# A change to a kernel

A Trainium2 kernel in Tile. Each change is traced through the code before it is run; then its result is given, and at the end why.

## The inputs

From the reference program:

~~~python
kernel_name = 'mk_prb_d2_jaxref_r8_d4d57d'
~~~

The reference program's inputs, by name, type and shape:

~~~text
L0_attn_X: float32 [8, 256, 128]
L0_attn_ln_g: float32 [128]
L0_attn_ln_b: float32 [128]
L0_attn_W_up1: float32 [256, 128]
L0_attn_conv_w: float32 [256, 1, 4]
L0_attn_conv_b: float32 [256]
L0_attn_W_ll: float32 [288, 256]
L0_attn_b_ll: float32 [288]
L0_attn_A_log: float32 [256, 16]
L0_attn_W_up2: float32 [256, 128]
L0_attn_W_down: float32 [128, 256]
L0_attn_b_down: float32 [128]
L0_ffn_Wr: float32 [128, 8]
L0_ffn_W1: float32 [8, 128, 512]
L0_ffn_b1: float32 [8, 512]
L0_ffn_W2: float32 [8, 512, 128]
L0_ffn_b2: float32 [8, 128]
L1_attn_Wq: float32 [8, 16, 16]
L1_attn_Wk: float32 [8, 16, 16]
L1_attn_Wv: float32 [8, 16, 16]
L1_attn_W1: float32 [128, 128]
L1_attn_W2: float32 [128, 128]
L1_attn_gn_w: float32 [128]
L1_attn_gn_b: float32 [128]
L1_ffn_Wr: float32 [128, 16]
L1_ffn_br: float32 [16]
L1_ffn_W1: float32 [16, 128, 512]
L1_ffn_b1: float32 [16, 512]
L1_ffn_W2: float32 [16, 512, 128]
L1_ffn_b2: float32 [16, 128]
~~~

## The kernel

This version passes the check below. Parts that the changes do not touch are left out, as marked.

~~~python
from contextlib import ExitStack
import concourse.bass as bass
import concourse.tile as tile
from concourse import mybir
from concourse.masks import make_identity
from concourse._compat import with_exitstack
F32 = mybir.dt.float32
I32 = mybir.dt.int32
BF16 = mybir.dt.bfloat16
AF = mybir.ActivationFunctionType
ALU = mybir.AluOpType
AX = mybir.AxisListType
PSUM = bass.MemoryType.PSUM
P = 128
NB = 8
L = 256
NT = NB * L
NC = NT // P
DM = 128
D = 256
ND = D // P
N = 16
K = 4
E0 = 8
CAP = 512
NS = CAP // P
LO = 32
HI = CAP // LO
DI = 512
NH = DI // P
E1 = 16
HEADS = 8
HD = DM // HEADS
EPS = 1e-5
BLK = 512
NBLK = NT // BLK
NG = 4
# ... lines 38 to 43 stand in the diff
WB = DI + NH * DM + NH
@with_exitstack
def block_kernel(ctx: ExitStack, tc: tile.TileContext, a: dict, out: bass.AP):
    nc = tc.nc
    def bc(ap, axis, n):
        shape = list(ap.shape)
        shape.insert(axis, n)
        return ap.unsqueeze(axis).to_broadcast(shape)
    const = ctx.enter_context(tc.tile_pool(name="const", bufs=1))
    dram = ctx.enter_context(tc.tile_pool(name="dram", bufs=1, space=bass.MemoryType.DRAM))
    xn_d = dram.tile([NT, DM + E0], F32, name="xn_d")
    acc_d = dram.tile([NT, DM], F32, name="acc_d")
    xs_d = dram.tile([T1 * P, ROW1], F32, name="xs_d")
    C_d = dram.tile([NB, N * L], F32, name="C_d")
    y_d = dram.tile([2 * NT + T1 * P, DM], F32, name="y_d")
    ident = const.tile([P, P], F32, name="ident")
    make_identity(nc, ident)
    ones = const.tile([P, P], F32, name="ones")
    nc.gpsimd.memset(ones, 1.0)
    triu = const.tile([P, P], F32, name="triu")
    nc.gpsimd.affine_select(
        out=triu, in_=ones, compare_op=ALU.is_gt, fill=0.0, base=0,
        pattern=[[1, P]], channel_multiplier=-1,
    )
    eye = const.tile([P, BK], F32, name="eye")
    nc.vector.tensor_reduce(
        eye, ident.rearrange("p (r j) -> p j r", j=BK), AX.X, ALU.add
# ... lines 71 to 75 left out
    eps_t = const.tile([P, 1], F32, name="eps_t")
    nc.gpsimd.memset(eps_t, EPS)
    iota_i = const.tile([P, P], I32, name="iota_i")
    nc.gpsimd.iota(iota_i, pattern=[[1, P]], base=0, channel_multiplier=0)
# ... lines 80 to 82 left out
    nc.gpsimd.iota(tok_i[:, 0, :], pattern=[[0, NC]], base=0, channel_multiplier=NC)
    nc.gpsimd.iota(tok_i[:, 1, :], pattern=[[1, NC]], base=0, channel_multiplier=0)
    tok_f = const.tile([P, 2, NC], F32, name="tok_f")
    nc.vector.tensor_copy(tok_f, tok_i)
    runs = const.tile([P, E0, NC], F32, name="runs")
# ... lines 88 to 95 left out
    nc.gpsimd.iota(free_i, pattern=[[P, T1]], base=2 * NT, channel_multiplier=1)
# ... lines 97 to 99 left out
    nc.gpsimd.iota(rev_i, pattern=[[-1, E1]], base=E1, channel_multiplier=0)
    rev_f = const.tile([P, E1], F32, name="rev_f")
    nc.vector.tensor_copy(rev_f, rev_i)
    def load(name, shape, src=None, pool=const):
        t = pool.tile(shape, F32, name=name + "_sb")
        tf = t.rearrange("p a b -> p (a b)") if src is not None and len(src.shape) < len(shape) else t
        nc.sync.dma_start(tf, a[name] if src is None else src)
        return t
    mid = ctx.enter_context(tc.tile_pool(name="mid", bufs=1))
    ypr = mid.tile([P, NC, DM], F32, name="ypr")
    def order(i, j):
        tc.add_manual_dep(
            i.ins, j.ins.name,
            mybir.DependencyInfo(mybir.DependencyClass.NoSync, mybir.DependencyReason.DATA),
            reason="order",
        )
    def after_all(i, *groups):
        for g in groups:
            for j in g:
                tc.add_manual_dep(
                    i.ins, j.ins.name,
                    mybir.DependencyInfo(mybir.DependencyClass.Sync, mybir.DependencyReason.DATA),
                    reason="rows by index",
                )
    with ExitStack() as l0:
        ET = mybir.EngineType
        l0.enter_context(tc.manual_schedule(engines={ET.PE, ET.Activation, ET.DVE, ET.Pool}))
        main = l0.enter_context(tc.tile_pool(name="main", bufs=1))
        ps_u = l0.enter_context(tc.tile_pool(name="ps_u", bufs=2, space=PSUM))
        ps_y = l0.enter_context(tc.tile_pool(name="ps_y", bufs=1, space=PSUM))
        ps_m = l0.enter_context(tc.tile_pool(name="ps_m", bufs=2, space=PSUM))
        py = ps_y.tile([P, 2, 2 * L], F32, name="py")
        pyv = py[:, :, 0:L].rearrange("p i (d l) -> p i d l", d=ND)
# ... lines 133 to 144 stand in the diff
        wcv = main.tile([P, K, D], F32, name="wcv")
        An = main.tile([P, ND, N], F32, name="An")
        rA = main.tile([P, ND, N], F32, name="rA")
        def load0(*args):
            return load(*args, pool=main)
        x = main.tile([P, NC, DM], F32, name="x", tag="c8")
# ... lines 151 to 177 stand in the diff
        for j in range(2):
            nc.sync.dma_start(
                wdown[j * BK : (j + 1) * BK],
                a["wdown"].rearrange("(c i p) e -> p c i e", p=BK, i=2),
            )
        b2x = load0("b2x", [P, NB, DM])
# ... lines 184 to 265 stand in the diff
                            pu, wcv[:, k, dc * P : (dc + 1) * P], XnT[:, 2 * q + h, k : k + L],
# ... lines 267 to 306 stand in the diff
                nc.scalar.activation(z[:, dc, :], pd, AF.Abs, bias=bll_d[:, dc : dc + 1])
# ... lines 308 to 340 stand in the diff
                        nc.tensor.transpose(
                            px[:, c, kc * P : (kc + 1) * P],
                            xq[:, kc, (2 * i + c) * P : (2 * i + c + 1) * P], ident,
                        )
                b = 2 * q + i
# ... lines 346 to 358 stand in the diff
        XgT = {}
        idx = main.tile([P, E0, NS], I32, name="idx")
        gs = main.tile([P, E0, NS], F32, name="gs")
        GT = main.tile([P, P], F32, name="GT")
        tab1 = py[:, 1, L:]
        jl = tab1[:, 0:P].rearrange("p (e c) -> p e c", c=NC)
        jh = tab1[:, P:].rearrange("p (e c) -> p e c", c=NC)
        tok = tab[:, 64 : 64 + 2 * NC].rearrange("p (k c) -> p k c", k=2)
        def small(name, dt=F32, **kw):
            return main.tile([P, E0, NC], dt, name=name, **kw)
        def search():
            for i in range(30 // SB):
                nc.vector.tensor_tensor(
                    cand, bc(thr, 1, NK), bc(bits[:, i, :], 2, E0), ALU.bitwise_or
                )
                ge = main.tile([P, NK, E0, NC], BF16, name=f"ge{i}", tag="ge")
                nc.vector.tensor_tensor(
                    ge, bc(sc, 1, NK), bc(cand.bitcast(F32), 3, NC), ALU.is_ge
                )
                cp = main.tile([P, NK, E0], BF16, name=f"cp{i}", tag="cp", bufs=2)
                with nc.allow_low_precision(reason="whole numbers up to 16"):
                    nc.vector.tensor_reduce(cp, ge, AX.X, ALU.add)
                yield
                pc = bank(f"pc{i}", [P, NK, E0])
                nc.tensor.matmul(
# ... lines 384 to 386 left out
                keep = main.tile([P, NK, E0], I32, name=f"keep{i}", tag="keep", bufs=2)
                nc.vector.tensor_scalar(keep, pc, CAP - 0.5, None, ALU.is_ge)
                m = main.tile([P, E0], I32, name=f"m{i}", tag="m", bufs=2)
                with nc.allow_low_precision(reason="whole numbers up to 7"):
                    nc.vector.tensor_reduce(m, keep.rearrange("p k e -> p e k"), AX.X, ALU.add)
                nc.vector.scalar_tensor_tensor(
                    thr, m, 30 - SB * (i + 1), thr, ALU.logical_shift_left, ALU.bitwise_or
                )
            def before(v, inc, tag):
                pp = bank(f"pp_{tag}", [P, E0, NC])
# ... lines 397 to 400 left out
            def runs_before(v, tag):
                inc = small(f"inc_{tag}", tag="inc")
                nc.vector.tensor_tensor_scan(
                    inc.rearrange("p e c -> p (e c)"), runs.rearrange("p e c -> p (e c)"),
                    v.rearrange("p e c -> p (e c)"), 0.0, ALU.mult, ALU.add,
# ... lines 406 to 408 left out
            thr_b = bc(thr.bitcast(F32), 2, NC)
            gt = small("gt")
            nc.vector.tensor_tensor(gt, sc, thr_b, ALU.is_gt)
            eq = small("eq", tag="eq")
            nc.vector.tensor_tensor(eq, sc, thr_b, ALU.is_equal)
            cgt = main.tile([P, E0], F32, name="cgt")
            nc.vector.tensor_reduce(cgt, gt, AX.X, ALU.add)
            inc = runs_before(eq, "eq")
            yield
            pc = bank("pcg", [P, E0])
            nc.tensor.matmul(pc, ones, cgt, start=True, stop=True)
            pe = before(eq, inc, "eq")
            room = main.tile([P, E0], F32, name="room")
            nc.vector.tensor_scalar(room, pc, -1.0, float(CAP), ALU.mult, ALU.add)
            fit = small("fit", tag="fit")
            nc.vector.tensor_tensor(fit, pe, bc(room, 2, NC), ALU.is_lt)
# ... lines 425 to 427 left out
            G = main.tile([P, 2, NB, E0], F32, name="G")
            nc.vector.tensor_mul(
                G.rearrange("p j b e -> p e b j"), gt.rearrange("p e (b j) -> p e b j", j=2),
                sc.rearrange("p e (b j) -> p e b j", j=2),
            )
            slot = small("slot")
            nc.vector.tensor_scalar(slot, gt, -4096.0, 4096.0, ALU.mult, ALU.add)
            yield
            pp = before(gt, inc, "sel")
            nc.vector.tensor_add(slot, slot, pp)
            pg = bank("pG", [P, P])
            nc.tensor.transpose(pg, G.rearrange("p j b e -> p (j b e)"), ident)
            nc.scalar.copy(GT, pg)
            yield
# ... lines 442 to 449 left out
        def select(e):
            ol = main.tile([P, NC, LO], BF16, name=f"ol{e}", tag="ol")
            nc.vector.tensor_tensor(
                ol, bc(iota_f[:, 0:LO], 1, NC), bc(jl[:, e, :], 2, LO), ALU.is_equal
            )
            oh = main.tile([P, NC, HI], F32, name=f"oh{e}", tag="oh")
            nc.vector.tensor_tensor(
                oh, bc(iota_f[:, 0:HI], 1, NC), bc(jh[:, e, :], 2, HI), ALU.is_equal
            )
            rr = main.tile([P, NC, 2, HI], BF16, name=f"rr{e}", tag="rr")
            for k in range(2):
                nc.vector.tensor_mul(rr[:, :, k, :], oh, bc(tok[:, k, :], 2, HI))
            yield
            pi = bank(f"pi{e}", [LO, 2, HI])
# ... lines 464 to 468 left out
            tk = main.tile([P, 2, NS], I32, name=f"tk{e}", tag="tk", bufs=2)
            for g in range(P // LO):
                nc.scalar.copy(tk[g * LO : (g + 1) * LO], pi[:, :, g * NS : (g + 1) * NS])
            yield
            nc.gpsimd.tensor_add(idx[:, e, :], tk[:, 0, :], tk[:, 1, :])
            yield
            xg = main.tile([P, NS, DM + E0], F32, name=f"xg{e}", tag="xg", bufs=2)
            for s in range(NS):
# ... lines 477 to 480 left out
                if s % 2:
                    yield
            yield
            pt = bank(f"pxg{e}", [P, CAP])
            for s in range(NS):
                nc.tensor.transpose(pt[:, s * P : (s + 1) * P], xg[:, s, 0:DM], ident)
            if e % 4 == 0:
                XgT[e // 4] = main.tile(
                    [P, 4, CAP], F32, name=f"XgT{e // 4}", tag=("a8", "b8")[e // 4]
                )
            nc.scalar.copy(XgT[e // 4][:, e % 4, :], pt)
            nc.scalar.copy(gs[:, e, :], xg[:, :, DM + e])
            yield
        added = []
        def scatter(e, s, oc):
            i = nc.gpsimd.indirect_dma_start(
                out=acc_d,
                out_offset=bass.IndirectOffsetOnAxis(ap=idx[:, e, s : s + 1], axis=0),
                in_=oc, in_offset=None, compute_op=ALU.add,
            )
            if s:
                tc.declare_no_dep(
                    i.ins, group=f"added{e}", reason="an expert's rows are all different"
                )
            after_all(i, acc0, added[4 * (e - 1) : 4 * e] if e else [])
            tc.add_to_no_dep_group(f"added{e}", i.ins)
            added.append(i)
        def experts():
            w12 = {}
            def weights(e):
                w1 = main.tile([P, DI], F32, name=f"w1_{e}", tag="w1", bufs=2)
                nc.sync.dma_start(w1, a["w1_0"][e])
                w2 = main.tile([P, NH, DM], F32, name=f"w2_{e}", tag="w2", bufs=2)
# ... lines 514 to 517 left out
            for e in range(E0):
                if e + 1 < E0:
                    weights(e + 1)
                w1, w2 = w12[e]
                ht = main.tile([P, NH, CAP], F32, name=f"ht{e}", tag=("c8", "d8")[e % 2])
                for half in range(2):
                    ph = {}
                    for hc in (2 * half, 2 * half + 1):
                        ph[hc] = bank(f"ph{e}_{hc}", [P, CAP])
                        nc.tensor.matmul(
                            ph[hc], w1[:, hc * P : (hc + 1) * P], XgT[e // 4][:, e % 4, :],
                            start=True, stop=True,
                        )
                    for hc in ph:
                        nc.scalar.activation(
                            ht[:, hc, :], ph[hc], AF.Gelu, bias=b1_0[:, e, hc : hc + 1]
                        )
                    if half == 0:
                        if late is not None:
                            scatter(*late)
                            late = None
                        yield "hidden"
                exp_and_ln()
                yield
                for s in range(NS):
                    po = bank(f"po{e}_{s}", [P, DM])
# ... lines 544 to 548 left out
                    oc = main.tile([P, DM], F32, name=f"oc{e}_{s}", tag="oc", bufs=4)
                    nc.scalar.activation(oc, po, AF.Copy, scale=gs[:, e, s : s + 1])
                    if late is not None:
                        scatter(*late)
                    late = e, s, oc
                    yield
            scatter(*late)
            yield
        units = [(b, g, dc) for b in range(NB) for g in range(N // NG) for dc in range(ND)]
        PER = len(units) // NB
        Bd, Cb, pys, U, ab, hh = {}, {}, {}, {}, {}, {}
        def spread_c(b, g):
            t = main.tile([P, NG, L], F32, name=f"Cb{b}_{g}", tag="Cb", bufs=3)
            nc.sync.dma_start(
                t.rearrange("p n l -> p (n l)"),
                C_d[b, g * NG * L : (g + 1) * NG * L].partition_broadcast(P),
            )
            Cb[b, g] = t
        def spread_b(b, g):
            t = main.tile([P, 4, 2, BK], F32, name=f"Bd{b}_{g}", tag="Bd", bufs=3)
            j = 4 * (b % 2)
            for i in range(2):
                w = slice(2 * i, 2 * i + 2)
                nc.gpsimd.tensor_tensor(
                    t[:, w], eye.unsqueeze(1).unsqueeze(1).to_broadcast([P, 2, 2, BK]),
                    bc(BT[b // 2][:, j + 2 * i : j + 2 * i + 2, NG * g + 2 : NG * g + 4], 3, BK),
                    ALU.mult,
                )
            Bd[b, g] = t
        def x_times_b(k):
            b, g, dc = units[k]
            U[k] = ps_u.tile([P, NG, L], F32, name=f"u{k}", tag="u")
            for c in range(2):
                for half in range(2):
                    for r in range(2):
                        rows = slice(r * BK, (r + 1) * BK)
                        t0 = c * P + half * BK
                        nc.tensor.matmul(
                            U[k][:, 2 * r : 2 * r + 2, t0 : t0 + BK],
                            xT[b][r ^ half][rows, c, dc * P : (dc + 1) * P],
                            Bd[b, g][rows, 2 * c + half], start=True, stop=True,
                        )
        def decays(k):
            b, g, dc = units[k]
            ab[k] = main.tile([P, NG, L], F32, name=f"ab{k}", tag="ab", bufs=3)
            for n in range(NG):
                nc.scalar.activation(
                    ab[k][:, n, :], delta[b // 2][:, dc, (b % 2) * L : (b % 2 + 1) * L], AF.Exp,
                    scale=An[:, dc, g * NG + n : g * NG + n + 1],
                )
        def steps(k):
            hh[k] = main.tile([P, NG, L], F32, name=f"h{k}", tag="h", bufs=4)
            nc.vector.scalar_tensor_tensor(U[k], ab[k], -1.0, U[k], ALU.add, ALU.mult)
            nc.vector.memset(ab[k][:, :, 0:1], 0.0)
            hf, af, uf = (t.rearrange("p n l -> p (n l)") for t in (hh[k], ab[k], U[k]))
            return nc.vector.tensor_tensor_scan(hf, af, uf, 0.0, ALU.mult, ALU.add)
        def times_c(k, w):
            b, g, dc = units[k]
            nc.gpsimd.tensor_mul(hh[k][:, w], hh[k][:, w], Cb[b, g][:, w])
        def sums(k):
            b, g, dc = units[k]
            for n in range(NG):
                for i, j in ((0, 0), (1, 1), (0, 1), (1, 0)):
                    rows, cols = slice(i * BK, (i + 1) * BK), slice(j * BK, (j + 1) * BK)
                    nc.tensor.matmul(
                        pyv[cols, i, dc, :], dg[rows, dc, g * NG + n, :],
                        hh[k][rows, n, j * P : (j + 1) * P],
                        start=(g == 0 and dc == 0 and n == 0),
                        stop=(k % PER == PER - 1 and n == NG - 1),
                    )
        def gated(b):
            t = gate[b // 2][:, :, :, b % 2, :]
            nc.vector.tensor_mul(t, pyv, t)
        def down(b):
            po = [bank(f"pyo{b}_{j}", [P, DM]) for j in range(2)]
            for d in range(ND):
                for i in range(2):
                    for j in range(2):
                        rows = slice(j * BK, (j + 1) * BK)
                        nc.tensor.matmul(
                            po[j], gate[b // 2][rows, i, d, b % 2, :], wdown[rows, d, i, :],
                            start=(d == 0 and i == 0), stop=False,
                        )
            for j in range(2):
                rows = slice(j * BK, (j + 1) * BK)
# ... lines 634 to 668 stand in the diff
                nc.gpsimd.tensor_add(t, t, xn[:, 4 * h : 4 * h + 4, :])
                yield
                nc.gpsimd.tensor_add(t, t, bc(bdown, 1, 4))
# ... lines 672 to 693 stand in the diff
                sums(k - 2)
            if part == "hidden":
                next(work)
            if 1 <= k <= len(units):
                times_c(k - 1, slice(0, NG))
            if k + 2 < len(units):
                decays(k + 2)
                if dc == 0:
                    spread_c(*units[k + 2][0:2])
            if k + 4 < len(units) and dc == 0:
                spread_b(*units[k + 4][0:2])
            if k < len(units):
                if k >= PER + 4 and (k - 4) % PER == 0:
                    down((k - 4) // PER - 1)
            elif k == len(units) + 1:
                gated(NB - 1)
# ... lines 710 to 719 stand in the diff
                running.append(t)
                chosen += 1
            if k == 20:
                i = nc.sync.dma_start(xs_v[:, :, 0 : DM + 1], bc(zrow, 1, T1))
                after_all(i, [scanned])
                unused.append(i)
            if k == 40:
                with nc.allow_non_contiguous_dma(reason="one word of each row"):
                    unused.append(
                        nc.sync.dma_start(xs_v[:, :, DM + 1 :], free_i.bitcast(F32).unsqueeze(2))
                    )
        for _ in work:
            pass
        for t in running:
            for _ in t:
                pass
    l1 = ctx.enter_context(ExitStack())
    l1.enter_context(tc.manual_schedule(engines={ET.PE, ET.Activation, ET.DVE}))
    main = l1.enter_context(tc.tile_pool(name="main1", bufs=1))
    work = l1.enter_context(tc.tile_pool(name="work1", bufs=2))
    ps_a = l1.enter_context(tc.tile_pool(name="ps_a", bufs=6, space=PSUM))
    ps_r = l1.enter_context(tc.tile_pool(name="ps_r", bufs=2, space=PSUM))
    def bank1(name, shape):
        return ps_a.tile(shape, F32, name=name, tag="a")
    x1 = main.tile([P, NC, DM], F32, name="x1")
    accv = acc_d.rearrange("(p c) d -> p c d", p=P)
    quarter = [slice(4 * q, 4 * q + 4) for q in range(4)]
# ... lines 747 to 764 left out
    for k in range(2):
        nc.gpsimd.iota(
            xk[:, :, k, DM + 1].bitcast(I32), pattern=[[1, NC]], base=k * NT,
            channel_multiplier=NC,
        )
    xn = xk[:, :, 0, 0:DM]
    st = main.tile([P, NC, 6], F32, name="st1")
    mv = main.tile([P, NC, 2], F32, name="mv1")
    sd = main.tile([P, NC], F32, name="sd1")
    rs = main.tile([P, NC], F32, name="rs1")
    xnT = main.tile([P, NT], F32, name="xn1T")
# ... lines 776 to 778 left out
    nc.scalar.copy(wv, pw)
    nc.scalar.activation(sd[:, 0:1], eps_t, AF.Sqrt)
    pl = bank1("pl1", [P, NC, E1])
    def deviation(q):
# ... lines 783 to 786 left out
        for c in range(4 * q, 4 * q + 4):
            nc.vector.bn_aggr(mv[:, c, :], st[:, c, :])
        nc.scalar.activation(sd[:, qs], mv[:, qs, 1], AF.Sqrt, bias=eps_t)
    def normal(q):
        qs = quarter[q]
        nc.vector.reciprocal(rs[:, qs], sd[:, qs])
        pt = bank1(f"pt1_{q}", [P, BLK])
        for c in range(4 * q, 4 * q + 4):
            nc.vector.tensor_scalar(
                xn[:, c, :], x1[:, c, :], mv[:, c, 0:1], rs[:, c : c + 1],
                ALU.subtract, ALU.mult,
            )
        for j in range(4):
            nc.tensor.transpose(pt[:, j * P : (j + 1) * P], xn[:, 4 * q + j, :], ident)
        nc.scalar.copy(xnT[:, q * BLK : (q + 1) * BLK], pt)
    def logits(q):
        for c in range(4 * q, 4 * q + 4):
            nc.tensor.matmul(
                pl[:, c, :], xnT[:, c * P : (c + 1) * P], wr1, start=True, stop=True
# ... lines 806 to 814 left out
    exp_and_ln()
    decay = main.tile([P, HEADS, 3 * P], F32, name="decay_sb")
    last = nc.vector.tensor_copy(rs[:, 0:1], rs[:, 0:1])
    after_all(nc.sync.dma_start(decay, a["decay"]), [last])
    qk = {}
    def project_qk(q, g):
        for nm, w in (("q", wq[g]), ("k", wk[g])):
            t = main.tile([P, BLK], F32, name=f"{nm}T{g}_{q}", tag=f"{nm}T{g}", bufs=2)
            pq = bank1(f"p{nm}{g}_{q}", [P, BLK])
            nc.tensor.matmul(pq, w, xnT[:, q * BLK : (q + 1) * BLK], start=True, stop=True)
            nc.scalar.copy(t, pq)
            qk[q, nm, g] = t
    def project_v(q):
        pv = bank1(f"pv{q}", [P, 4, DM])
        for j in range(4):
            c = 4 * q + j
            nc.tensor.matmul(pv[:, j, :], xnT[:, c * P : (c + 1) * P], wv, start=True, stop=True)
        for g in range(2):
            nc.scalar.copy(
# ... lines 834 to 837 left out
    nc.vector.tensor_add(pr, pl, bc(br1, 1, NC))
    mx = main.tile([P, NC], F32, name="mx1")
    nc.vector.tensor_reduce(mx, pr, AX.X, ALU.max)
    nc.vector.tensor_sub(pr, pr, bc(mx, 2, E1))
    nc.scalar.activation(pr, pr, AF.Exp)
    for g in range(2):
        project_qk(0, g)
    sm = main.tile([P, NC], F32, name="sm1")
    nc.vector.tensor_reduce(sm, pr, AX.X, ALU.add)
    nc.vector.reciprocal(sm, sm)
    nc.vector.tensor_mul(pr, pr, bc(sm, 2, E1))
    sg = main.tile([P, NT], F32, name="sg")
    for q in range(NBLK):
        pg = bank1(f"pgl{q}", [P, BLK])
        nc.tensor.matmul(pg, w1a, xnT[:, q * BLK : (q + 1) * BLK], start=True, stop=True)
        nc.scalar.activation(sg[:, q * BLK : (q + 1) * BLK], pg, AF.Silu)
    nc.scalar.copy(xk[:, :, 1, 0:DM], xn)
    left = main.tile([P, NC, E1], F32, name="left")
    hits = []
    for k in range(2):
        src = left if k else pr
        g = xk[:, :, k, DM]
        nc.vector.tensor_reduce(g, src, AX.X, ALU.max)
        hit = main.tile([P, NC, E1], F32, name=f"hit{k}")
        nc.vector.tensor_tensor(hit, src, bc(g, 2, E1), ALU.is_equal)
        nc.vector.tensor_mul(hit, hit, bc(rev_f, 1, NC))
        nc.vector.tensor_reduce(mx, hit, AX.X, ALU.max)
        nc.vector.tensor_tensor(hit, bc(rev_f, 1, NC), bc(mx, 2, E1), ALU.is_equal)
# ... lines 866 to 871 left out
        for part in range(2):
# ... lines 873 to 892 left out
    def values(b, g, sts, pret):
        b0 = (b % 2) * L
        z = vz[(b // 2) % 2]
        for part in range(2):
            for i in range(4):
                cols = slice(part * 2 * P, (part + 2) * P if part == 0 else 3 * P)
# ... lines 899 to 903 left out
    def norm(q, pret):
        cols = slice(q * BLK, (q + 1) * BLK)
# ... lines 906 to 912 left out
        nc.scalar.activation(sq, pvar, AF.Sqrt, bias=eps_t)
# ... lines 914 to 954 left out
    first = scores(0, 0)
# ... lines 956 to 962 left out
    base = main.tile([P, E1], F32, name="base")
# ... lines 964 to 975 left out
    first = decayed(0, 0, first)
# ... lines 977 to 997 left out
    def gate_rows(q):
        pt = bank1(f"pgt{q}", [E1, BLK])
# ... lines 1000 to 1005 left out
    def rows(g):
# ... lines 1007 to 1010 left out
    def weights(t, after=None):
# ... lines 1012 to 1018 left out
    def tile_in(t):
        pt = bank1(f"pxt{t}", [P, P])
# ... lines 1021 to 1023 left out
    def tile_hidden(t):
# ... lines 1025 to 1031 left out
        for hc in range(NH):
            nc.scalar.activation(
                hids[t][:, hc, :], ph[:, hc, :], AF.Relu,
                bias=w[:, DI + NH * DM + hc : DI + NH * DM + hc + 1],
# ... lines 1036 to 1038 left out
        py = bank1(f"py1_{t}", [P, DM])
# ... lines 1040 to 1065 left out
    def group(i):
# ... lines 1067 to 1080 left out
        waiting.append((b, g, new, prets[q]))
    waiting = []
# ... lines 1083 to 1120 left out
    for q in range(4):
# ... lines 1122 to 1125 left out
        xq = x1[:, quarter[q], :]
# ... lines 1127 to 1166 left out
    w1, b1, w2 = np.asarray(w1), np.asarray(b1), np.asarray(w2)
    w2 = w2.reshape(E1, NH, P, DM).transpose(0, 2, 1, 3).reshape(E1, P, NH * DM)
# ... lines 1169 to 1171 left out
def _layout(i):
# ... lines 1173 to 1175 left out
    wll, bll = np.asarray(i["L0_attn_W_ll"]), np.asarray(i["L0_attn_b_ll"])
# ... lines 1177 to 1216 left out
def kernel(**inputs):
# ... lines 1218 to 1221 left out
    for name, v in _layout(inputs).items():
        arrays[f"in_{name}_dram"] = v
        args[name] = nc.dram_tensor(
# ... lines 1225 to 1231 left out
~~~

## The check

Each version is built for the chip and then run in the instruction-level simulator with its race detector on. The run must end, and the outputs must be finite and agree with the reference within bounds. A version can fail by a data race, a semaphore race, a deadlock, NaN or inf, wrong values, a read of memory that it has not written, or a refusal by the build. The simulator fills memory that was never written with NaN and refuses most reads of bytes that still belong to an earlier tile. Tile gives a tile its slot at its first write; tiles of one tag take their slots in the order in which the code first writes them, while other ready work may be reordered; a deadlock over slots is found when the kernel is built.

## Change 1, to the kernel above

~~~diff
--- before.py
+++ after.py
@@ -38,6 +38,7 @@
 EXP_LN = 6
 PADL = L + K - 1
 SB = 3
+WARM = 24
 BK = 64
 T1 = 2 * NT // P + E1 - 1
 ROW1 = DM + 2
@@ -133,12 +134,14 @@
         tab = py[:, 0, L:]
         def bank(name, shape):
             return ps_m.tile(shape, F32, name=name, tag="m")
-        def exp_and_ln():
+        def set_of(n):
             nc.scalar.add_instruction(
                 mybir.InstLoadActFuncSet(
-                    name=nc.get_next_instruction_name(), act_func_set_id=EXP_LN, ins=[], outs=[]
-                )
-            )
+                    name=nc.get_next_instruction_name(), act_func_set_id=n, ins=[], outs=[]
+                )
+            )
+        def exp_and_ln():
+            set_of(EXP_LN)
         dg = main.tile([P, ND, N, BK], F32, name="dg")
         sc = main.tile([P, E0, NC], F32, name="sc")
         XnT = main.tile([P, NB, PADL], F32, name="XnT")
@@ -151,27 +154,27 @@
         xv = a["x"].rearrange("(c p) d -> p c d", p=P)
         for q in range(4):
             nc.sync.dma_start(x[:, 4 * q : 4 * q + 4, :], xv[:, 4 * q : 4 * q + 4, :])
-        alog = load0("alog", [P, ND, N], a["alog"].rearrange("(c p) n -> p c n", p=P))
+        ln_g = load0("ln_g", [P, 1])
+        ln_b = load0("ln_b", [P, 1])
         wup1 = load0("wup1", [P, D])
         conv_w = main.tile([P, K, D], F32, name="conv_w", tag="Cb", bufs=3)
         nc.sync.dma_start(
             conv_w.rearrange("p k d -> p (k d)"),
             a["conv_w"].rearrange("k d -> (k d)").partition_broadcast(P),
         )
-        ln_g = load0("ln_g", [P, 1])
-        ln_b = load0("ln_b", [P, 1])
+        conv_b = load0("conv_b", [P, ND])
+        alog = load0("alog", [P, ND, N], a["alog"].rearrange("(c p) n -> p c n", p=P))
+        wll = load0("wll", [P, ND, D + 2 * N], a["wll"].rearrange("(c p) e -> p c e", p=P))
+        bll_d = load0("bll_d", [P, ND])
+        bll_bc = load0("bll_bc", [2 * N, 1])
+        wup2 = load0("wup2", [P, D])
         wr0 = load0("wr0", [P, E0])
-        conv_b = load0("conv_b", [P, ND])
         NK = (1 << SB) - 1
         bits = main.tile([P, 30 // SB, NK], I32, name="bits")
         nc.sync.dma_start(
             bits.rearrange("p a b -> p (a b)"),
             a["bits"].rearrange("a b -> (a b)").partition_broadcast(P),
         )
-        wup2 = load0("wup2", [P, D])
-        wll = load0("wll", [P, ND, D + 2 * N], a["wll"].rearrange("(c p) e -> p c e", p=P))
-        bll_d = load0("bll_d", [P, ND])
-        bll_bc = load0("bll_bc", [2 * N, 1])
         bdown = load0("bdown", [P, DM], a["bdown"].partition_broadcast(P))
         b1_0 = load0("b1_0", [P, E0, NH])
         wdown = main.tile([P, ND, 2, DM], F32, name="wdown_sb")
@@ -184,82 +187,86 @@
         st = main.tile([P, NC, 6], F32, name="st")
         mv = main.tile([P, NC, 2], F32, name="mv")
         sd = main.tile([P, NC], F32, name="sd")
-        exp_and_ln()
-        nc.scalar.activation(An, alog, AF.Exp)
+        rs = main.tile([P, NC], F32, name="rs")
+        vi = main.tile([P, NC], F32, name="vi")
+        nm = main.tile([P, NC], F32, name="nm")
+        rv = main.tile([P, NC], F32, name="rv")
+        xn = main.tile([P, NC, DM], F32, name="xn", tag="d8")
+        xh = main.tile([P, NC, DM], F32, name="xh", tag="a8")
+        xnT = main.tile([P, NT], F32, name="xnT", tag="b8")
         nc.scalar.activation(sd[:, 0:1], eps_t, AF.Sqrt)
         nc.gpsimd.memset(XnT[:, :, 0 : K - 1], 0.0)
-        for c in range(NC):
-            if c == 8:
-                nc.vector.tensor_scalar(An, An, -1.0, None, ALU.mult)
-                nc.vector.reciprocal(rA, An)
+        nc.gpsimd.tensor_tensor(wcv, bc(wup1, 1, K), conv_w, ALU.mult)
+        def variance(c):
             nc.vector.bn_stats(st[:, c, :], x[:, c, :])
             nc.vector.bn_aggr(mv[:, c, :], st[:, c, :])
-        nc.scalar.activation(sd, mv[:, :, 1], AF.Sqrt, bias=eps_t)
-        for dc in range(ND):
-            for n in range(0, N, 8):
-                nc.gpsimd.tensor_tensor(
-                    dg[:, dc, n : n + 8], bc(eye, 1, 8), bc(rA[:, dc, n : n + 8], 2, BK), ALU.mult
-                )
-        nc.gpsimd.tensor_tensor(wcv, bc(wup1, 1, K), conv_w, ALU.mult)
-        rs = main.tile([P, NC], F32, name="rs")
-        nc.vector.reciprocal(rs, sd)
-        vi = main.tile([P, NC], F32, name="vi")
-        nc.vector.tensor_mul(vi, mv[:, :, 1], rs)
-        nc.vector.tensor_mul(vi, vi, rs)
-        nc.scalar.activation(vi, vi, AF.Sqrt, bias=eps_t)
-        nm = main.tile([P, NC], F32, name="nm")
-        nc.vector.scalar_tensor_tensor(nm, mv[:, :, 0], -1.0, rs, ALU.mult, ALU.mult)
-        xn = main.tile([P, NC, DM], F32, name="xn", tag="d8")
-        xh = main.tile([P, NC, DM], F32, name="xh", tag="a8")
-        def normalize(c):
-            nc.vector.tensor_scalar(
-                xn[:, c, :], x[:, c, :], mv[:, c, 0:1], rs[:, c : c + 1], ALU.subtract, ALU.mult
-            )
-        normalize(0)
-        nc.vector.reciprocal(vi, vi)
-        rv = main.tile([P, NC], F32, name="rv")
-        nc.vector.tensor_mul(rv, rs, vi)
-        nc.vector.tensor_mul(nm, nm, vi)
-        xnT = main.tile([P, NT], F32, name="xnT", tag="b8")
-        pts = {}
-        def transposes(h, lo, src, nm_):
-            if lo == 0:
-                pts[h, nm_] = ps_u.tile([P, 8, P], F32, name=f"pt_{nm_}{h}", tag="u")
-            for j in range(lo, lo + 4):
-                nc.tensor.transpose(pts[h, nm_][:, j, :], src[:, 8 * h + j, :], ident)
-        for h in range(2):
-            for g in range(2):
-                q = 2 * h + g
-                cols = slice(q * BLK, (q + 1) * BLK)
-                for c in range(4 * q, 4 * q + 4):
-                    nc.scalar.activation(
-                        xh[:, c, :], x[:, c, :], AF.Identity,
-                        bias=nm[:, c : c + 1], scale=rv[:, c : c + 1],
-                    )
-                    if c:
-                        normalize(c)
-                transposes(h, 4 * g, xh, "xh")
-                transposes(h, 4 * g, xn, "xn")
-                nc.scalar.activation(
-                    XnT[:, 2 * q : 2 * q + 2, K - 1 :],
-                    pts[h, "xh"][:, 4 * g : 4 * g + 4, :].rearrange("p (b j) l -> p b (j l)", j=2),
-                    AF.Identity, bias=ln_b, scale=ln_g,
-                )
-                nc.vector.tensor_copy(
-                    xnT[:, cols], pts[h, "xn"][:, 4 * g : 4 * g + 4, :].rearrange("p j l -> p (j l)")
-                )
+        def deviations(cs):
+            nc.scalar.activation(sd[:, cs], mv[:, cs, 1], AF.Sqrt, bias=eps_t)
+            nc.vector.reciprocal(rs[:, cs], sd[:, cs])
+            nc.vector.tensor_mul(vi[:, cs], mv[:, cs, 1], rs[:, cs])
+            nc.vector.tensor_mul(vi[:, cs], vi[:, cs], rs[:, cs])
+            nc.scalar.activation(vi[:, cs], vi[:, cs], AF.Sqrt, bias=eps_t)
+            nc.vector.scalar_tensor_tensor(
+                nm[:, cs], mv[:, cs, 0], -1.0, rs[:, cs], ALU.mult, ALU.mult
+            )
+            nc.vector.reciprocal(vi[:, cs], vi[:, cs])
+            nc.vector.tensor_mul(rv[:, cs], rs[:, cs], vi[:, cs])
+            nc.vector.tensor_mul(nm[:, cs], nm[:, cs], vi[:, cs])
+        def inner(c):
+            nc.scalar.activation(
+                xh[:, c, :], x[:, c, :], AF.Identity, bias=nm[:, c : c + 1], scale=rv[:, c : c + 1]
+            )
+        def inner_rows(c0, n, name):
+            pt = bank(f"pt_xh{name}", [P, n, P])
+            for j in range(n):
+                nc.tensor.transpose(pt[:, j, :], xh[:, c0 + j, :], ident)
+            nc.scalar.activation(
+                XnT[:, c0 // 2 : (c0 + n) // 2, K - 1 :],
+                pt.rearrange("p (b j) l -> p b (j l)", j=2),
+                AF.Identity, bias=ln_b, scale=ln_g,
+            )
+        def outer(q):
+            for c in range(4 * q, 4 * q + 4):
+                nc.vector.tensor_scalar(
+                    xn[:, c, :], x[:, c, :], mv[:, c, 0:1], rs[:, c : c + 1], ALU.subtract, ALU.mult
+                )
+        def outer_rows(q):
+            pt = bank(f"pt_xn{q}", [P, 4, P])
+            for j in range(4):
+                nc.tensor.transpose(pt[:, j, :], xn[:, 4 * q + j, :], ident)
+            nc.scalar.copy(xnT[:, q * BLK : (q + 1) * BLK], pt.rearrange("p j l -> p (j l)"))
+        warm = bank("warm", [P, P])
+        for _ in range(WARM):
+            nc.tensor.matmul(warm, ident, ident, start=True, stop=True)
+        for c in range(4):
+            variance(c)
+        deviations(slice(0, 4))
+        for c in range(4, NC):
+            variance(c)
+        for c in range(2):
+            inner(c)
+        inner_rows(0, 2, "0a")
+        for c in range(2, 4):
+            inner(c)
+        deviations(slice(4, NC))
+        inner_rows(2, 2, "0b")
         xn_dv = xn_d.rearrange("(p c) d -> p c d", p=P)
-        nc.sync.dma_start(xn_dv[:, :, 0:DM], xn)
         xm = {}
         gate, delta, xT, BT = {}, {}, {}, {}
-        def front(q):
-            cols = slice(q * BLK, (q + 1) * BLK)
-            win = slice(2 * q, 2 * q + 2)
-            xq = main.tile([P, ND, BLK], F32, name=f"xm{q}", tag="xm")
-            gq = main.tile([P, 2, ND, 2, P], F32, name=f"gate{q}", tag="gate", bufs=2)
-            xm[q], gate[q] = xq, gq
+        def front(q, hs=(0, 1)):
+            h0, n = hs[0], len(hs)
+            W = n * L
+            ts = slice(h0 * L, h0 * L + W)
+            win = slice(2 * q + h0, 2 * q + h0 + n)
+            at_once = q == 0 and h0 == 0
+            if h0 == 0:
+                xm[q] = main.tile([P, ND, BLK], F32, name=f"xm{q}", tag="xm")
+                gate[q] = main.tile([P, 2, ND, 2, P], F32, name=f"gate{q}", tag="gate", bufs=2)
+                delta[q] = main.tile([P, ND, BLK], F32, name=f"delta{q}", tag="delta", bufs=2)
+                BT[q] = main.tile([P, 8, N + 2], F32, name=f"BT{q}", tag="BT", bufs=2)
+            xq, gq, dq, BTq = xm[q], gate[q], delta[q][:, :, ts], BT[q]
             for dc in range(ND):
-                for h in range(2):
+                for h in hs:
                     pu = bank(f"pu{dc}_{h}_{q}", [P, L])
                     for k in range(K):
                         nc.tensor.matmul(
@@ -267,40 +274,41 @@
                             start=(k == 0), stop=(k == K - 1),
                         )
                     nc.scalar.activation(
-                        xq[:, dc, h * L : (h + 1) * L], pu, AF.Silu if q == 0 else AF.Identity,
+                        xq[:, dc, h * L : (h + 1) * L], pu, AF.Silu if at_once else AF.Identity,
                         bias=conv_b[:, dc : dc + 1],
                     )
                     yield
-            for i in range(2):
-                pg = bank(f"pg{i}_{q}", [P, ND, 2, P])
-                for dc in range(ND):
-                    for j in range(2):
-                        nc.tensor.matmul(
-                            pg[j * BK : (j + 1) * BK, dc],
-                            wup2[:, dc * P + i * BK : dc * P + (i + 1) * BK],
-                            XnT[:, win, K - 1 + j * P : K - 1 + (j + 1) * P],
-                            start=True, stop=True,
-                        )
-                if q == 0:
-                    nc.scalar.activation(gq[:, i], pg, AF.Silu)
-                else:
-                    nc.scalar.copy(gq[:, i], pg)
-            yield
-            if q:
-                for f in (
-                    xq.rearrange("p d l -> p (d l)"), gq.rearrange("p i d b l -> p (i d b l)")
-                ):
+            def gates():
+                for i in range(2):
+                    pg = bank(f"pg{i}_{q}_{h0}", [P, ND, n, P])
+                    for dc in range(ND):
+                        for j in range(2):
+                            nc.tensor.matmul(
+                                pg[j * BK : (j + 1) * BK, dc],
+                                wup2[:, dc * P + i * BK : dc * P + (i + 1) * BK],
+                                XnT[:, win, K - 1 + j * P : K - 1 + (j + 1) * P],
+                                start=True, stop=True,
+                            )
+                    nc.scalar.copy(gq[:, i, :, h0 : h0 + n, :], pg)
+            def silu_gates():
+                for i in range(2):
+                    f = gq[:, i, :, h0 : h0 + n, :]
+                    if n == 2:
+                        f = f.rearrange("p d b l -> p (d b l)")
                     nc.scalar.activation(f, f, AF.Silu)
+            if not at_once:
+                gates()
+                yield
+                nc.scalar.activation(xq[:, :, ts], xq[:, :, ts], AF.Silu)
+                silu_gates()
             exp_and_ln()
-            dq = main.tile([P, ND, BLK], F32, name=f"delta{q}", tag="delta", bufs=2)
-            z = main.tile([P, ND, BLK], F32, name=f"z{q}", tag="z")
-            w = main.tile([P, ND, BLK], F32, name=f"w{q}", tag="w")
-            delta[q] = dq
+            z = main.tile([P, ND, BLK], F32, name=f"z{q}_{h0}", tag="z")[:, :, 0:W]
+            w = main.tile([P, ND, BLK], F32, name=f"w{q}_{h0}", tag="w")[:, :, 0:W]
             for dc in range(ND):
-                pd = bank(f"pd{dc}_{q}", [P, BLK])
+                pd = bank(f"pd{dc}_{q}_{h0}", [P, W])
                 for kc in range(ND):
                     nc.tensor.matmul(
-                        pd, wll[:, kc, dc * P : (dc + 1) * P], xq[:, kc, :],
+                        pd, wll[:, kc, dc * P : (dc + 1) * P], xq[:, kc, ts],
                         start=(kc == 0), stop=(kc == ND - 1),
                     )
                 nc.scalar.activation(dq[:, dc, :], pd, AF.Relu, bias=bll_d[:, dc : dc + 1])
@@ -308,33 +316,33 @@
                 yield
             nc.scalar.activation(z, z, AF.Exp, scale=-1.0)
             nc.scalar.activation(w, z, AF.Identity, bias=ones[:, 0:1])
-            pb = bank(f"pbc{q}", [2 * N, BLK])
+            pb = bank(f"pbc{q}_{h0}", [2 * N, W])
             for kc in range(ND):
                 nc.tensor.matmul(
-                    pb, wll[:, kc, D:], xq[:, kc, :], start=(kc == 0), stop=(kc == ND - 1)
-                )
-            BC = main.tile([2 * N, BLK], F32, name=f"BC{q}", tag="BC")
+                    pb, wll[:, kc, D:], xq[:, kc, ts], start=(kc == 0), stop=(kc == ND - 1)
+                )
+            BC = main.tile([2 * N, BLK], F32, name=f"BC{q}_{h0}", tag="BC")[:, 0:W]
             nc.scalar.activation(BC, pb, AF.Identity, bias=bll_bc)
             nc.sync.dma_start(
-                C_d[2 * q : 2 * q + 2].rearrange("b (n l) -> n b l", l=L),
+                C_d[2 * q + h0 : 2 * q + h0 + n].rearrange("b (n l) -> n b l", l=L),
                 BC[N:, :].rearrange("n (b l) -> n b l", l=L),
             )
             yield
             nc.vector.scalar_tensor_tensor(z, w, -1.0, z, ALU.add, ALU.subtract)
             nc.scalar.activation(w, w, AF.Ln)
-            BTq = main.tile([P, 8, N + 2], F32, name=f"BT{q}", tag="BT", bufs=2)
-            BT[q] = BTq
-            pbt = bank(f"pbt{q}", [P, 8, N + 2])
+            js = range(4 * h0, 4 * (h0 + n))
+            jn = slice(4 * h0, 4 * (h0 + n))
+            pbt = bank(f"pbt{q}_{h0}", [P, 8, N + 2])
             own = [(slice(0, BK), slice(2, N + 2)), (slice(BK, P), slice(0, N))]
             for rows, at in own:
-                for j in range(8):
+                for j in js:
                     nc.tensor.matmul(
-                        pbt[rows, j, at], BC[0:N, j * BK : (j + 1) * BK], ident[0:N, 0:N],
-                        start=True, stop=True,
+                        pbt[rows, j, at], BC[0:N, j * BK - h0 * L : (j + 1) * BK - h0 * L],
+                        ident[0:N, 0:N], start=True, stop=True,
                     )
             for rows, at in own:
-                nc.scalar.copy(BTq[rows, :, at], pbt[rows, :, at])
-            for i in range(2):
+                nc.scalar.copy(BTq[rows, jn, at], pbt[rows, jn, at])
+            for i in hs:
                 px = bank(f"pxT{q}_{i}", [P, 2, D])
                 for c in range(2):
                     for kc in range(ND):
@@ -346,13 +354,23 @@
                 xTb = main.tile([P, 2, D], F32, name=f"xT{b}", tag="xT", bufs=3)
                 xSb = main.tile([P, 2, D], F32, name=f"xS{b}", tag="xS", bufs=3)
                 nc.scalar.copy(xTb, px)
-                nc.sync.dma_start(xSb[0:BK], xTb[BK:P])
-                nc.sync.dma_start(xSb[BK:P], xTb[0:BK])
+                if at_once:
+                    nc.vector.tensor_copy(xSb[0:BK], px[BK:P])
+                    nc.vector.tensor_copy(xSb[BK:P], px[0:BK])
+                else:
+                    nc.sync.dma_start(xSb[0:BK], xTb[BK:P])
+                    nc.sync.dma_start(xSb[BK:P], xTb[0:BK])
                 xT[b] = xTb, xSb
-                if i == 0:
-                    nc.gpsimd.tensor_sub(dq, dq, z)
-                    yield
+                if i == h0:
+                    (nc.vector if at_once else nc.gpsimd).tensor_sub(dq, dq, z)
+                    if n == 2:
+                        yield
             nc.vector.tensor_add(dq, dq, w)
+            if at_once:
+                yield
+                gates()
+                silu_gates()
+                exp_and_ln()
             yield
         thr = tab[:, 0:E0].bitcast(I32)
         cand = tab[:, E0 : E0 + NK * E0].bitcast(I32).rearrange("p (k e) -> p k e", k=NK)
@@ -634,35 +652,37 @@
                 nc.tensor.matmul(po[j], GT[rows, :], b2x[rows, b, :], start=False, stop=True)
             for j in range(2):
                 nc.scalar.copy(ypr[:, 2 * b + j, :], po[j])
-        pl = bank("pl", [P, NC, E0])
-        for c in range(NC):
-            nc.tensor.matmul(
-                pl[:, c, :], xnT[:, c * P : (c + 1) * P], wr0, start=True, stop=True
-            )
-        mx = main.tile([P, NC], F32, name="mx")
-        nc.vector.tensor_reduce(mx, pl, AX.X, ALU.max)
-        ex = main.tile([P, NC, E0], F32, name="ex")
-        nc.vector.tensor_tensor(ex, pl, bc(mx, 2, E0), ALU.subtract)
-        exp_and_ln()
-        nc.scalar.activation(ex, ex, AF.Exp)
-        sm = main.tile([P, NC], F32, name="sm")
-        nc.vector.tensor_reduce(sm, ex, AX.X, ALU.add)
-        nc.vector.reciprocal(sm, sm)
-        nc.vector.tensor_mul(ex, ex, bc(sm, 2, E0))
-        nc.sync.dma_start(xn_dv[:, :, DM:], ex)
-        nc.vector.tensor_copy(sc, ex.rearrange("p c e -> p e c"))
-        nc.vector.memset(thr, 0)
-        find = search()
-        next(find)
-        for i, _ in enumerate(front(0)):
-            if i % 2 and i < 10:
-                next(find)
-        spread_c(0, 0)
-        spread_b(0, 0)
-        spread_b(0, 1)
-        decays(0)
-        x_times_b(0)
-        decays(1)
+        def others():
+            for q in range(1, 4):
+                for c in range(4 * q, 4 * q + 4):
+                    inner(c)
+                inner_rows(4 * q, 4, str(q))
+                outer(q - 1)
+                outer_rows(q - 1)
+                yield
+            outer(3)
+            outer_rows(3)
+            nc.sync.dma_start(xn_dv[:, :, 0:DM], xn)
+            yield
+            pl = bank("pl", [P, NC, E0])
+            for c in range(NC):
+                nc.tensor.matmul(
+                    pl[:, c, :], xnT[:, c * P : (c + 1) * P], wr0, start=True, stop=True
+                )
+            mx = main.tile([P, NC], F32, name="mx")
+            nc.vector.tensor_reduce(mx, pl, AX.X, ALU.max)
+            ex = main.tile([P, NC, E0], F32, name="ex")
+            nc.vector.tensor_tensor(ex, pl, bc(mx, 2, E0), ALU.subtract)
+            nc.scalar.activation(ex, ex, AF.Exp)
+            yield
+            sm = main.tile([P, NC], F32, name="sm")
+            nc.vector.tensor_reduce(sm, ex, AX.X, ALU.add)
+            nc.vector.reciprocal(sm, sm)
+            nc.vector.tensor_mul(ex, ex, bc(sm, 2, E0))
+            nc.sync.dma_start(xn_dv[:, :, DM:], ex)
+            nc.vector.tensor_copy(sc, ex.rearrange("p c e -> p e c"))
+            nc.vector.memset(thr, 0)
+            yield from search()
         def base():
             for h in range(4):
                 t = x[:, 4 * h : 4 * h + 4, :]
@@ -672,22 +692,45 @@
                 yield
             acc0.append(nc.sync.dma_start(acc_d.rearrange("(p c) d -> p c d", p=P), x))
         acc0 = []
-        running = [find, base()]
-        START = {0: [front, 1], 17: [front, 2], 33: [front, 3]}
+        for i, _ in enumerate(front(0, (0,))):
+            if i == 2:
+                nc.scalar.activation(An, alog, AF.Exp)
+                nc.vector.tensor_scalar(An, An, -1.0, None, ALU.mult)
+                nc.vector.reciprocal(rA, An)
+                for dc in range(ND):
+                    for n in range(0, N, 8):
+                        nc.gpsimd.tensor_tensor(
+                            dg[:, dc, n : n + 8], bc(eye, 1, 8), bc(rA[:, dc, n : n + 8], 2, BK),
+                            ALU.mult,
+                        )
+            if i == 5:
+                spread_c(0, 0)
+                spread_b(0, 0)
+                spread_b(0, 1)
+                decays(0)
+                x_times_b(0)
+                decays(1)
+        find = others()
+        running = [front(0, (1,)), find]
+        START = {4: front(1), 17: front(2), 33: front(3)}
         SEL0 = None
         chosen = 0
-        PACE = 5
+        first = None
+        PACE = 6
         work = experts()
         for k in range(len(units) + 4):
             if k in START:
-                f, q = START[k]
-                running.insert(0, f(q))
+                running.insert(0, START[k])
             if k < len(units):
                 if k >= PER + 2 and (k - 2) % PER == 0:
                     gated((k - 2) // PER - 1)
                 b, g, dc = units[k]
                 scanned = steps(k)
-            part = next(work, None) if 0 in XgT else None
+            part = None
+            if first is None and 0 in XgT:
+                first = k + 1
+            if first is not None and k >= first and (k - first) % PACE < 5:
+                part = next(work, None)
             if k + 1 < len(units):
                 x_times_b(k + 1)
             if 2 <= k < len(units) + 2:
@@ -710,10 +753,13 @@
             elif k == len(units) + 2:
                 down(NB - 1)
             for t in list(running):
-                if next(t, 0) == 0:
-                    running.remove(t)
-                    if t is find:
-                        SEL0 = k + 1
+                for _ in range(2 if SEL0 is None else 1):
+                    if next(t, 0) == 0:
+                        running.remove(t)
+                        if t is find:
+                            SEL0 = k + 1
+                            running.append(base())
+                        break
             if SEL0 is not None and k >= SEL0 and (k - SEL0) % PACE == 0 and chosen < E0:
                 t = select(chosen)
                 next(t)
~~~

### Trace

**1. Hunks.**
- `WARM = 24`; `set_of(n)` wraps the table load.
- Loads are reordered.
- The layer norm is split into `variance`, `deviations`, `inner`, `inner_rows`, `outer` and `outer_rows`. Its transposes move from `ps_u` tag "u" to `bank` (tag "m", 2 slots). 24 matmuls go into `warm`. The `xn_d` store moves.
- `front(q, hs)` can do one batch: `ts`, `win`, `W`. `xm`, `gate`, `delta` and `BT` are allocated at `h0 == 0`. `gates` and `silu_gates` are new. `z`, `w` and `BC` are sliced, and `pbt` is indexed by `js`. VectorE copies go from `px` to `xSb`.
- The router moves into `others()`, which ends in `search()`.
- `An`, `rA` and `dg` move to `i == 2` and the first units to `i == 5`. `START`, `PACE` and `first` change.
- Generators advance twice per k until `SEL0`. `base()` starts after `find`.

**2. Prologue writers.** `deviations(0:4)` follows `variance(0..3)`, and `inner(0..3)` read `nm` and `rv` in columns 0..3. `inner_rows(0,2)` writes `XnT[:,0:1]` from `pt` [P,2,P]. `inner_rows(2,2)` writes batch 1. `warm` is [P,P] fp32, written with start and stop and never read, so its slot frees after the last matmul. Every read has an earlier writer.

**3. Yields of `front(0,(0,))`.** pu gives i=0,1; pd gives i=2,3; the `C_d` store i=4. The `n == 2` yield is skipped. The at_once yield after `tensor_add(dq, dq, w)` is i=5.
- At i=2, `exp_and_ln()` has already been issued before `An`.
- At i=5, `C_d[0]`, `BT[0][:,0:4]`, `xT[0]` and `delta[0][:,:,0:256]` are complete.
- `spread_b(0,g)` reads j 0..3 and columns `4g+2:4g+4`. For g=0 these are 2:4, inside both `own` ranges.

Nothing unwritten is read.

**4. New VectorE copies.** `tensor_copy(xSb[0:BK], px[BK:P])` has one PSUM input, 64 partitions, and starts at 64 and 0. The Trainium skill ("DVE: scalar operands, raw-bit mode, write accounting and state across instructions") counts engine channels from an instruction's start partition. The equal-start refusal in the Trainium skill ("VectorE: DVE Perf Modes") concerns instructions with two SBUF inputs, and this copy has one input. `nc.scalar.copy(xTb, px)` reads the same bank, and Tile serialises two engines on one bank of a tile. `px` is 2·256·4 = 2048 B, one bank.

**5. `front(0,(1,))` against the units.** `PER` = 64/8 = 8. Its yields are pu 2, gates 1, pd 2, `C_d` 1 and the final 1, seven in all. They are taken as 2,2,2,1 at k=0..3, and the generator ends at k=3. Batch 1 is first needed by `spread_b(units[8])` at k=4, and by `decays(8)` and `spread_c` at k=6.

Its Silu covers `xq[:,:,256:512]` only, and `gq[...,1:2,:]`. The `BC` columns `j*64-256` for j=4..7 give 0..256. `z`, `w` and `BC` reuse one slot each, after readers that were issued earlier.

**6. `front(1)` from k=4.** Its yields are 4+1+2+1+1+1 = 10, so at two per k it covers k=4..8.
- `BT[1]` is written in the 9th `next`, at the end of k=8. It is needed by `spread_b(units[16])` at k=12.
- `xT` has 3 slots: batches 0, 1, 2, then batch 3 at k=8. Batch 3 needs batch 0's slot, whose last reader `x_times_b(7)` is issued at k=6.
- `xm1` follows all readers of `xm0`, which ended at k=3.
- `gate` and `delta` take their second slots.

No cycle arises.

**7. Fronts 2 and 3.** `others` has 5 yields. `search` has 10 loop yields plus 3 visible ones, and possibly more in left-out lines. About 18 yields at two per k end near k=9, so `SEL0` is about 10 and these fronts run one step per k, with unchanged starts.
- `gate2` is first written at k=21. It needs `down(1)`, issued when (k-4)//8-1 = 1, which is k=20.
- `xT4` is written at k=25 and `xT5` at k=26, after `x_times_b(15)` at k=14 and `x_times_b(23)` at k=22.
- `BT2` is written at k=25 and read at k=28.

Each wait points backward in program order.

**8. Shared tags a8, b8, c8, d8.**
- `XgT0` takes a8 after `xh`, last read at k=1. `XgT1` takes b8 after `xnT`, last read at k=2.
- `ht0` takes c8 from `x`, so its first write waits for `base()` and its `acc0` DMA.
- `base` is appended at k=S-1 and is not in that pass's list copy. It has 8 yields in k=S..S+7, and the DMA is issued at the end of k=S+8.
- `select(0)` gets a `next` at creation (end of k=S) and one per k after. Its yields are 1 (S), 2, 3, 4 and 5 (gather), 6 (S+5). `XgT[0]` is set at S+6.
- At S+7, `first` = S+8. The first `next(work)` at S+8 writes `ht0` on ScalarE, before the DMA is issued later in that same k.

Does this close a cycle? The Gelu waits for the release of `x`, which needs the last GpSimd add (issued at S+7) and the SyncE DMA. The last add precedes any GpSimd work of S+8. SyncE is not among the manually ordered engines, and the DMA depends only on the adds. Of the earlier SyncE work, `weights(0)` and `weights(1)` take free slots, and `spread_c` waits on readers issued earlier. No cycle is found.

The first `scatter` comes at the third `next(work)`. S+8 takes "hidden" plus one more `next`, S+9 does po0 and S+10 does scatter(0,0). By then `acc0` is filled. `ht1` on d8 comes after the reads of `xn` in `base`.

**9. Experts against selects.** One expert takes 5 paced calls ("hidden"+1, then four s) in each 6 k. Expert e starts at S+8+6e, with the pause at offset 5. `select(e)` starts at S+6e and writes `XgT` and `gs` at S+6e+6, two k ahead. With S≈10, `select(7)` ends near k=58 and expert 7 near k=64, below 68. Each expert finds its columns written.

**10. PSUM tag "m" across yields.** `pi` in `select` is written and copied within one segment. `pc` in `search` likewise. `pl` is consumed by the subtract before the yield. `pg` in `gates` is copied at once. `pp` in `before` lies partly in left-out lines. No bank is held over a visible yield.

`thr`, `cand`, `tok`, `jl` and `jh` sit in `py[:, :, L:]`, beside `sums` from k=2. `start=True` clears bits, not data, and Tile orders accesses within the tile. `memset(thr, 0)` precedes `search`.

**11. Activation sets.** `Exp` of `ex` lost its `exp_and_ln()`. It is issued at k=2, after `front(0,(1,))` ran Silu and `exp_and_ln()` in one segment at k=1. `Identity` and copy intervene. At_once `silu_gates` is followed by a reload before `decays(2)`. The Trainium skill ("ScalarE: Activation LUTs") also says the back end places a load before any activation that needs one.

**12. Forecast.** No certain fault appears. The riskiest places are the c8 handover from `x` to `ht0`, closed by `first = k + 1`, and the partition-shifting `px` copies. The version should pass.

Verdict before the run: it passes the check (chance of passing: 69 in 100).

### Result

The version passed the check. It also gave the right result on a Trainium2 chip.

## Why change 1 passed

A near version deadlocked:

~~~text
DeadlockException: Deadlock detected!
Tile w1_2_1980 (needed by I-1981, InstDMACopy from kernel.py::530) is waiting for a slot of tag 'w1' of pool 'main' (bufs=2); all of that tag's slots are held by w1_0_1584, w1_1_1588.
Tile w2_2_1982 (needed by I-1983, InstDMACopy from kernel.py::532) is waiting for a slot of tag 'w2' of pool 'main' (bufs=2); all of that tag's slots are held by w2_0_1586, w2_1_1590.
Tile xm1_570 (needed by I-579, InstActivation from kernel.py::276) is waiting for a slot of tag 'xm' of pool 'main' (bufs=1); all of that tag's slots are held by xm0_271.
[cut]
~~~

From that version to this one:

~~~diff
--- before.py
+++ after.py
@@ -713,5 +713,5 @@
         find = others()
         running = [front(0, (1,)), find]
-        START = {2: front(1), 17: front(2), 33: front(3)}
+        START = {4: front(1), 17: front(2), 33: front(3)}
         SEL0 = None
         chosen = 0
~~~

The place that the near version broke is tag "xm", which has one slot. This change splits batch pair 0, so `xm0` stays live until `front(0, (1,))` ends. At two steps per k, that generator issues its second `pd` matmuls and the `pb` matmuls at k=2, and the transposes of `xq` at k=3. `START = {4: front(1), ...}` puts the first write of `xm1` at k=4, behind all of them.

The rule comes from the code and the terms of the check. `tc.manual_schedule` keeps PE and Activation in written order, and a tile takes its slot at its first write. A one-slot tag therefore cannot be rewritten ahead of the old tile's readers where those readers depend on work behind that write in the same queue.

With `2: front(1)`, `running.insert(0, ...)` issues that write first at k=2. The message shows it: `xm1_570`, needed by I-579, waits for the slot held by `xm0_271`. The message is cut, so the rest of the cycle is read from the code. `BC` is written on ScalarE behind I-579, the `pbt` matmuls read `BC`, and the transposes that free `xm0` follow them on PE. The `w1_2_1980` and `w2_2_1982` waits are likely downstream, since their holders need later expert work. That deadlock is found at build, so it gives no program. A start at 3 is not run.

The trace in hindsight. The forecast was right. Steps 5 and 6 decided it: seven yields end `front(0, (1,))` at k=3, and `xm1` follows at k=4. Step 12 did not rank this as the riskiest place.

Step 8 is false in one count: "The first `scatter` comes at the third `next(work)`". It is the fourth: two at S+8, one at S+9, one at S+10. The k it gave and its conclusion stand.

Steps 7 and 9 took `SEL0` near 10 with parts of `search` left out, and step 10 rested on the left-out body of `before`. The build settles the c8 handover from `x` to `ht0`. The chip run gave the right result with the partition-shifting `px` copies.

To carry over. When a change splits or re-paces interleaved generators under `tc.manual_schedule`, count the yields. For each one-slot tag, check that the k of the new tile's first write comes after the k of the old tile's last read, including the order inside one k. Where the write comes first, as `ht0` does before the `acc0` DMA on tag "c8", check that the remaining readers do not depend on work behind that write in the queue that waits.
